# Two deformable convolution layers, each followed by a mixture-of-experts feed-forward block

A Trainium2 kernel in raw Bass, and a series of changes to it. Each change is traced through the code, then its result is given.

The 4 × 16 × 16 tokens lie on 128 partitions, eight tokens of 64 channels each, and all five engines run hand-synchronised programs with named semaphores. Each layer first samples the image in a small window: sync stores it into a zero-padded scratch and loads row slabs, tent weights are built, vector and gpsimd engine share the products, and in layer 0 the tensor engine adds up some of them in PSUM. `flag_finish` writes `flagi`, which selects a general path: sync loads 31 slabs of `wide` one after another into the single buffer `fslab`, while the vector engine's `tent_loop` accumulates every shift of each slab. `fslab_in` counts arrivals at 16 per DMA and `fslab_used` returns the buffer to sync. With the printed limits of -1.0 the general path is taken in both layers.

## The inputs

The reference program's inputs, by name, type and shape:

~~~text
x: float32 [4, 16, 16, 64]
L0_conv_in_w: float32 [64, 64]
L0_conv_in_b: float32 [64]
L0_conv_out_w: float32 [64, 64]
L0_conv_out_b: float32 [64]
L0_conv_off_w: float32 [64, 144]
L0_conv_off_b: float32 [144]
L0_conv_mask_w: float32 [64, 72]
L0_conv_mask_b: float32 [72]
L0_conv_dw_k: float32 [64, 1, 3, 3]
L0_conv_bn_g: float32 [64]
L0_conv_bn_b: float32 [64]
L0_conv_bn_m: float32 [64]
L0_conv_bn_v: float32 [64]
L0_ffn_gate_w: float32 [64, 8]
L0_ffn_gate_b: float32 [8]
L0_ffn_W1: float32 [8, 64, 128]
L0_ffn_b1: float32 [8, 128]
L0_ffn_W2: float32 [8, 128, 64]
L0_ffn_b2: float32 [8, 64]
L1_conv_w_init: float32 [1, 1, 64, 64]
L1_conv_b_init: float32 [64]
L1_conv_w_off: float32 [4, 3, 3, 16, 18]
L1_conv_b_off: float32 [4, 18]
L1_conv_w_dw: float32 [4, 3, 3, 1, 144]
L1_conv_b_dw: float32 [4, 144]
L1_conv_w_pw: float32 [4, 1, 1, 144, 16]
L1_conv_b_pw: float32 [4, 16]
L1_ffn_gate_w: float32 [64, 8]
L1_ffn_gate_b: float32 [8]
L1_ffn_w1: float32 [8, 64, 256]
L1_ffn_b1: float32 [8, 256]
L1_ffn_w2: float32 [8, 256, 64]
L1_ffn_b2: float32 [8, 64]
~~~

## The kernel

This version passes the check below. Parts that the changes do not touch are left out, as marked.

~~~python
from contextlib import ExitStack
import concourse.bass as bass
from concourse import mybir
F32 = mybir.dt.float32
I32 = mybir.dt.int32
ALU = mybir.AluOpType
ACT = mybir.ActivationFunctionType
AX = mybir.AxisListType
B, H, W, C = 4, 16, 16, 64
P = 128
J = B * H * W // P
HC = J
K = 9
G0, C0 = 8, 8
G1, C1 = 4, 16
GP0, GP1 = G0 * K, G1 * K
E, F0, F1 = 8, 128, 256
CAP = -(-5 * B * H * W // (4 * E))
WIN0 = 2
R0 = 1 + WIN0
R1 = 2
D0, D1 = 2 * WIN0 + 1, 3
N0, N1 = 2 * R0 + 1, 2 * R1 + 1
RB = 15
NB = 2 * RB + 1
BIGV = 3.4028234663852886e38
def V(t, p0, off, dims):
    if isinstance(t, tuple):
        t, off = t[0], t[1] + off
    pitch = 1
    for s in t.shape[1:]:
        pitch *= s
    return bass.AP(tensor=t, offset=p0 * pitch + off,
                   ap=[[dims[0][0] * pitch, dims[0][1]]] + [list(d) for d in dims[1:]])
def program(nc, a, out):
    ctx = ExitStack()
    with ctx:
        def sb(name, *shape, dt=F32):
            return ctx.enter_context(nc.sbuf_tensor(name, list(shape), dt))
        sems = {}
        def sem(name):
            if name not in sems:
                sems[name] = ctx.enter_context(nc.semaphore(name))
            return sems[name]
        def scratch(name, reach):
            return nc.dram_tensor(name, [B, H + 2 * reach, W + 2 * reach, C], F32)
        pad0, pad1 = scratch("pad0", R0), scratch("pad1", R1)
        wide = scratch("wide", RB)
        ps = ctx.enter_context(nc.psum_tensor("ps", [P, 8, 512], F32))
        def bank(i, p0, p1, *dims, off=0):
            return V(ps, p0, 512 * i + off, [[1, p1 - p0], *dims])
# ... lines 52 to 124 left out
        NPR = 4
        BIG = 19248
# ... lines 127 to 136 left out
        def bigv(off, *dims, p=P):
            return V(big, 0, off, [[1, p], *dims])
        SLAB0 = (HC + 2 * R0) * C
        SLAB1 = (HC + 2 * R1) * C
        TX, TY = N0 * SLAB0, N0 * SLAB0 + D0 * J * GP0
        AW = 0
        NA = J * G0 * N0 * N0
        AW = TY + D0 * J * GP0
        assert AW + NA <= BIG
        AD = N1 * SLAB1
        T1 = AD + 9 * J * GP1
        SM = T1 + 3 * J * 2 * GP1
        ST = SM + J * K * C
        STN = B * NP0
        assert ST + 5 * STN <= BIG, ST + 5 * STN
        block = ctx.enter_context(nc.Block())
        def sample_product(eng, V, big, ring, slot, py, d, size, ad):
            dy, dx = divmod(d, 3)
            return eng.tensor_tensor(
                V(ring, 0, slot * 1536, [[1, P], [512, 3], [C1, J * G1], [1, C1]]),
                bigv((py + dy) * size + dx * C, [C, 3], [C1, J * G1], [1, C1]),
                bigv(ad + d * J * GP1 + 3 * py, [1, 3], [K, J * G1], [0, C1]), ALU.mult)
        @block.sync
        def _(sp):
            def load(dst, name, s="wts"):
                sp.dma_start(dst, a[name]).then_inc(sem(s), 16)
# ... lines 163 to 191 left out
            def image_out(pad, reach, ready, stored):
                wd = W + 2 * reach
                sp.wait_ge(sem(ready), 1)
                for b in range(B):
                    dst = V2(pad, [[wd * C, H], [HC * C, 2], [1, HC * C]],
                             off=((b * (H + 2 * reach) + reach) * wd + reach) * C)
                    sp.dma_start(dst, V(img, 32 * b, 0, [[2, H], [1, 2], [1, HC * C]])
                                 if False else img[32 * b:32 * b + 32, :, :]).then_inc(sem(stored), 16)
            def slabs_in(pad, reach, stored, arrived):
                wd = W + 2 * reach
                n = 2 * reach + 1
                size = (HC + 2 * reach) * C
                sp.wait_ge(sem(stored), 16 * B)
                for b in range(B):
                    for h in range(2):
                        src = V2(pad, [[wd * C, H], [wd * C, n], [1, size]],
                                 off=(b * (H + 2 * reach) * wd + HC * h) * C)
                        dst = V(big, 32 * b + h, 0, [[2, H], [size, n], [1, size]])
                        sp.dma_start(dst, src).then_inc(sem(arrived), 16)
            def general_loads(tag):
                wd = W + 2 * RB
                flag = sp.value_load(flagi[0:1, tag:tag + 1], min_val=0, max_val=1)
                with sp.If(flag > 0):
                    n = B * (H + 2 * RB) * wd * C // P
                    sp.dma_start(V2(wide, [[n, P], [n // 4, 4], [1, n // 4]]),
                                 V(zero, 0, 0, [[1, P], [0, 4], [1, n // 4]])).then_inc(sem(f"wide_zero{tag}"), 16)
                    sp.wait_ge(sem(f"wide_zero{tag}"), 16)
                    for b in range(B):
                        dst = V2(wide, [[wd * C, H], [HC * C, 2], [1, HC * C]],
                                 off=((b * (H + 2 * RB) + RB) * wd + RB) * C)
                        sp.dma_start(dst, img[32 * b:32 * b + 32, :, :]).then_inc(sem(f"wide_img{tag}"), 16)
                    sp.wait_ge(sem(f"wide_img{tag}"), 16 * B)
                    with sp.Fori(1, NB + 1) as i:
                        sp.wait_ge(sem(f"fslab_used{tag}"), i)
                        for b in range(B):
                            rows = wide.ap()[b, bass.ds(i - 1, H), :, :].rearrange("r w c -> r (w c)")
                            for h in range(2):
                                sp.dma_start(V(fslab, 32 * b + h, 0, [[2, H], [1, (HC + 2 * RB) * C]]),
                                             rows[:, HC * h * C:(HC * h + HC + 2 * RB) * C]
                                             ).then_inc(sem(f"fslab_in{tag}"), 16)
                with sp.Else():
                    sp.nop()
            sp.wait_ge(sem("pad_zeroed"), 32)
            image_out(pad0, R0, "img0", "pad0_stored")
            slabs_in(pad0, R0, "pad0_stored", "slab0")
            sp.wait_ge(sem("flag0"), 1)
            general_loads(0)
            sp.wait_ge(sem("img1"), 1)
            image_out(pad1, R1, "img1", "pad1_stored")
            slabs_in(pad1, R1, "pad1_stored", "slab1")
            sp.wait_ge(sem("flag1"), 1)
# ... lines 243 to 245 left out
                         x0[:, :, :]).then_inc(sem("stored"), 16)
            sp.wait_ge(sem("stored"), 16)
        @block.gpsimd
        def _(pool):
            gp = nc.gpsimd
            n = [0]
            def step(ins):
                n[0] += 1
                ins.then_inc(sem("pool_step"), 1)
                pool.wait_ge(sem("pool_step"), n[0])
            gp.memset(mhalf[:, :], -0.5).then_inc(sem("mhalf"), 1)
            gp.memset(V(cpad, 0, 0, [[1, P], [1, 2 * NP0]]), 0.0).then_inc(sem("cpad_zero"), 1)
            step(gp.memset(ident[:, :], 0.0))
            gp.affine_select(out=ident[:, :], in_=ident[:, :], compare_op=ALU.not_equal, fill=1.0, base=0,
                             pattern=[[-1, P]], channel_multiplier=1).then_inc(sem("ident"), 1)
            gp.memset(zero[:, :], 0.0).then_inc(sem("zero_set"), 1)
            def inv_std(k, eps):
                pool.wait_ge(sem("mhalf"), 1)
                pool.wait_ge(sem("var"), k)
                gp.tensor_tensor(rstd[:, :], veps[:, :], mhalf[:, :], ALU.pow).then_inc(sem("rstd"), 1)
            inv_std(1, 0)
            pool.wait_ge(sem("bnv"), 1)
            gp.tensor_tensor(bn[:, 1:2], bn[:, 0:1], mhalf[:, 0:1], ALU.pow).then_inc(sem("bnr"), 1)
            for k in range(D0):
                last = gp.memset(cval[:, k:k + 1], float(WIN0 - k))
            last.then_inc(sem("cval"), 1)
            gp.memset(bigv(AW, [1, NA]), 0.0).then_inc(sem("A_zero"), 1)
            for c in range(1, D0 * D0, 2):
                i = c // 2
                dy, dx = divmod(c, D0)
                pool.wait_ge(sem("tenty"), dy + 1)
                pool.wait_ge(sem("tentx"), dx + 1)
                if i >= 2:
                    pool.wait_ge(sem("poolw_used"), i - 1)
                gp.tensor_tensor(ring[:, 576 * (i % 2):576 * (i % 2) + 576],
                                 bigv(TY + dy * J * GP0, [1, J * GP0]), bigv(TX + dx * J * GP0, [1, J * GP0]),
                                 ALU.mult).then_inc(sem("poolw"), 1)
# ... lines 283 to 285 left out
            for i, w in enumerate(order):
                if i >= 2:
                    pool.wait_ge(sem("acc0"), PE_COUNT(order[i - 2]))
                wy, wx = divmod(w, N0)
                gp.tensor_tensor(V(ring, 0, 2304 + 512 * (i % 2), [[1, P], [C0, J * G0], [1, C0]]),
                                 bigv(wy * SLAB0 + wx * C, [C0, J * G0], [1, C0]),
                                 bigv(AW + wx * N0 + wy, [N0 * N0, J * G0], [0, C0]),
                                 ALU.mult).then_inc(sem("pool_pr0"), 1)
            inv_std(2, 0)
            gp.memset(V(cpad1, 0, 0, [[1, P], [1, B * NP0]]), 0.0).then_inc(sem("cpad1_zero"), 1)
            gp.iota(pidx[:, 0:1], [[0, 1]], base=0, channel_multiplier=1).then_inc(sem("pidx"), 1)
            gp.iota(e4[:, :], [[1, G1]], base=0, channel_multiplier=0,
                    allow_small_or_imprecise_dtypes=True).then_inc(sem("pidx"), 1)
            for g in range(G1):
                gp.iota(V(base1, 0, g * K, [[1, P], [2 * GP1, J], [3, 3], [1, 3]]),
                        [[1, J], [0, 3], [1, 3]], base=-1, channel_multiplier=0,
                        allow_small_or_imprecise_dtypes=True)
                last = gp.iota(V(base1, 0, GP1 + g * K, [[1, P], [2 * GP1, J], [3, 3], [1, 3]]),
                               [[0, J], [1, 3], [0, 3]], base=-1, channel_multiplier=0,
                               allow_small_or_imprecise_dtypes=True)
            last.then_inc(sem("pidx"), 1)
            step(gp.memset(tri[:, :], 1.0))
            gp.affine_select(out=tri[:, :], in_=tri[:, :], compare_op=ALU.is_gt, fill=0.0, base=0,
                             pattern=[[1, P]], channel_multiplier=-1).then_inc(sem("tri"), 1)
            gp.memset(big1e4[:, 0, :], 1.0e4)
            gp.memset(big1e4[:, 1, :], -1.0e4)
            gp.memset(big1e4[:, 2, :], 0.0).then_inc(sem("limits"), 1)
            inv_std(3, 0)
            pool.wait_ge(sem("w_of"), 48)
            pool.wait_ge(sem("w_dp"), 48)
            pool.wait_ge(sem("gsel"), 1)
            for kt, rows in ((0, P), (1, C)):
                gp.tensor_tensor(V(w_ob, 0, kt * 216, [[1, rows], [36, 6], [9, G1], [1, 9]]),
                                 V(w_of, 0, kt * 54, [[1, rows], [9, 6], [0, G1], [1, 9]]),
                                 V(gsel, 0, 0, [[1, rows], [0, 6], [1, G1], [0, 9]]), ALU.mult
                                 ).then_inc(sem("w_ob"), 1)
            for kt in range(5):
                rows = P if kt < 4 else C
                gp.tensor_tensor(V(w_pb, 0, kt * C, [[1, rows], [C1, G1], [1, C1]]),
                                 V(w_dp, 0, kt * 26 + K, [[1, rows], [0, G1], [1, C1]]),
                                 V(gsel, 0, 0, [[1, rows], [1, G1], [0, C1]]), ALU.mult).then_inc(sem("w_pb"), 1)
            pool.wait_ge(sem("w_pb"), 5)
            for kt in range(5):
                rows = P if kt < 4 else C
                gp.tensor_tensor(V(w_cv, 0, kt * K * C, [[1, rows], [C, K], [1, C]]),
                                 V(w_dp, 0, kt * 26, [[1, rows], [1, K], [0, C]]),
                                 V(w_pb, 0, kt * C, [[1, rows], [0, K], [1, C]]), ALU.mult).then_inc(sem("w_cv"), 1)
            gp.memset(bigv(ST, [1, 5 * STN]), 0.0).then_inc(sem("st_zero"), 1)
            pool.wait_ge(sem("slab1"), 128)
            pool.wait_ge(sem("pairs"), 9)
            k = 0
            for c in range(27):
# ... lines 338 to 340 left out
                if k >= 1:
                    pool.wait_ge(sem("pool_pr1_used"), k)
                sample_product(gp, V, big, ring, 0, py, d, SLAB1, AD).then_inc(sem("pool_pr1"), 1)
                k += 1
            inv_std(4, 0)
        @block.scalar
        def _(act):
            sc = nc.scalar
            def copy_T(k, src_bank, m=C):
                act.wait_ge(sem("xT_ps"), k)
                if k == 1:
                    act.wait_ge(sem("ones_row"), 1)
                sc.copy(xT[0:m, :, :], bank(src_bank, 0, m, [1, J * P])).then_inc(sem("xT"), 1)
            def gate_exp(k):
                act.wait_ge(sem("gate_in"), k)
                sc.activation(ex[:, :, :], lgw[:, :, :], ACT.Exp).then_inc(sem("gate_ex"), 1)
# ... lines 357 to 407 left out
            act.wait_ge(sem("conv_ps"), 1)
            sc.activation(xT[0:C, :, :], bank(4, 0, C, [1, 1024]), ACT.Identity, bias=b_cv[:, 0:1]
                          ).then_inc(sem("convT"), 1)
            copy_T(5, 0)
# ... lines 412 to 424 left out
        def _(pe):
            mm, tr = nc.tensor.matmul, nc.tensor.transpose
            def xn_transposes(k, first_bank=0):
                pe.wait_ge(sem("xn"), k)
                pe.wait_ge(sem("ident"), 1)
                for j in range(J):
                    last = tr(bank(first_bank + j // 4, 0, C, [1, P], off=(j % 4) * P), xn[:, j, 0, :], ident[:, :])
                last.then_inc(sem("xT_ps"), 1)
            def project(w, first_bank, width, done, slot=C):
                for j in range(J):
                    last = mm(bank(first_bank, 0, P, [1, width], off=j * slot), xT[:, j, :], w,
                              start=True, stop=True)
                last.then_inc(sem(done), 1)
            pe.wait_ge(sem("xn"), 1)
# ... lines 439 to 441 left out
            last.then_inc(sem("xT_ps"), 1)
            pe.wait_ge(sem("xT"), 1)
            pe.wait_ge(sem("w_proj0"), 16)
            project(w_in[:, :], 2, C, "img0_ps")
            pe.wait_ge(sem("x1T"), 1)
            pe.wait_ge(sem("w_offm"), 48)
            for j in range(J):
                for hf in range(2):
                    p0 = C * hf
                    last = mm(bank(4 + j // 2, p0, p0 + C, [1, 3 * GP0], off=256 * (j % 2)),
                              V(x1T, p0, j, [[1, C], [J, C]]), w_om[p0:p0 + C, :], start=True, stop=True)
            last.then_inc(sem("om_ps"), 1)
            seen = {"pool": 0, "dve": 0}
            first = True
            for w in PE_ORDER:
                who = OWNER(w)
# ... lines 458 to 470 left out
            last.then_inc(sem("xT_ps"), 1)
            pe.wait_ge(sem("xT"), 2)
            pe.wait_ge(sem("w_o0"), 16)
            project(w_out[:, :], 2, C, "x1_ps")
            def experts(tag, n, w1, w2, b2, k):
                for hf in range(2):
                    for f in range(n):
# ... lines 478 to 480 left out
                        mm(bank(i % 2, 0, P, [1, 512]), w1[:, P * f:P * f + P],
                           xT[:, 4 * hf:4 * hf + 4, :], start=True, stop=True).then_inc(sem(f"h{tag}_ps"), 1)
                    if hf == 0:
                        pe.wait_ge(sem("cw"), k)
# ... lines 485 to 488 left out
                        for j in range(J):
                            last = mm(bank(5, 0, P, [1, C], off=C * j), cwT[:, j, :], b2[:, :], start=True, stop=True)
                        last.then_inc(sem("yb_ps"), 1)
                    pe.wait_ge(sem(f"h{tag}"), (hf + 1) * n)
                    for jj in range(4):
# ... lines 494 to 497 left out
                        for e in range(E):
                            for f in range(per):
                                ft = e * per + f
                                last = mm(bank(2 + i % 2, 0, P, [1, C], off=e * C),
                                          bigv(ft * 512 + jj * P, [1, P]), w2(ft), start=(f == 0), stop=(f == per - 1),
                                          skip_group_check=True)
                        last.then_inc(sem(f"y{tag}_ps"), 1)
            xn_transposes(2)
            pe.wait_ge(sem("xT"), 3)
            pe.wait_ge(sem("w_ffn0"), 64)
            project(w_g0[:, :], 4, E, "gate_ps", slot=E)
            experts(0, E, w_10, lambda f: w_20[:, C * f:C * f + C], b_20, 1)
            xn_transposes(3)
            pe.wait_ge(sem("xT"), 4)
            pe.wait_ge(sem("w_i1"), 32)
            project(w_i1[:, 0, :], 2, C, "img1_ps")
            for n in range(2):
                last = mm(bank(4 + n, 0, P, [1, 512]), w_i1[:, :, :], xT[:, 4 * n:4 * n + 4, :], start=True, stop=True)
            last.then_inc(sem("imgT_ps"), 1)
            pe.wait_ge(sem("w_ob"), 2)
# ... lines 518 to 520 left out
                for kt, rows, dy in ((0, P, 0), (1, C, 2)):
                    for kx in range(3):
                        last = mm(bank(n, 0, 72, [1, 512]), V(w_ob, 0, kt * 216 + kx * 72, [[1, rows], [1, 72]]),
                                  V(cpad1, 0, 2 * n * NP0 + dy * (W + 2) + kx,
                                    [[1, rows], [NP0, 2], [W + 2, H], [1, W]]),
                                  start=(k == 0), stop=(k == 5))
                        k += 1
            last.then_inc(sem("offT_ps"), 1)
            pe.wait_ge(sem("offT"), 1)
            for j in range(J):
                last = tr(bank(2 + j // 4, 0, P, [1, 72], off=(j % 4) * P), V(fslab, 0, j, [[1, 72], [J, P]]),
                          ident[0:72, 0:72])
            last.then_inc(sem("off1_ps"), 1)
            pe.wait_ge(sem("off_max"), 2)
            tr(bank(6, 0, 1, [1, P]), flagf[:, 1:2], ident[:, :]).then_inc(sem("off_maxT"), 1)
            pe.wait_ge(sem("w_pb"), 5)
            for kt in range(5):
                rows = P if kt < 4 else C
                last = mm(bank(7, 0, C, [1, 1]), w_pb[0:rows, kt, :], w_dp[0:rows, kt, K + C1:K + C1 + 1],
                          start=(kt == 0), stop=(kt == 4))
            last.then_inc(sem("b_cv_ps"), 1)
            pe.wait_ge(sem("w_cv"), 5)
            for kt in range(5):
                rows = P if kt < 4 else C
                pe.wait_ge(sem("sampled"), SM_READY[kt])
                if kt >= 2:
                    pe.wait_ge(sem("st"), 4 * (kt - 1))
                if kt == 0:
                    pe.wait_ge(sem("off1"), 1)
                for j in range(J):
                    last = tr(bank(2 * (kt % 2) + j // 4, 0, rows, [1, P], off=(j % 4) * P),
# ... lines 552 to 563 left out
            for j in range(J):
                last = tr(bank(2, 0, P, [1, C], off=j * C), V(xT, 0, j, [[1, C], [J, P]]), ident[0:C, 0:C])
            last.then_inc(sem("x3_ps"), 1)
            xn_transposes(4)
            pe.wait_ge(sem("xT"), 5)
            pe.wait_ge(sem("w_ffn1"), 64)
            project(w_g1[:, :], 4, E, "gate_ps", slot=E)
            pe.wait_ge(sem("tri"), 1)
            pe.wait_ge(sem("tot"), 1)
            mm(bank(5, 0, P, [1, E]), tri[:, :], cum[:, J - 1, :], start=True, stop=True).then_inc(sem("before"), 1)
            experts(1, 2 * E, w_11, lambda f: w_21[:, f, :], b_21, 2)
        @block.vector
        def _(dve):
            v = nc.vector
            n = [0]
            def step(ins):
                n[0] += 1
                ins.then_inc(sem("dve_step"), 1)
                dve.wait_ge(sem("dve_step"), n[0])
# ... lines 583 to 595 left out
            def off_flag(tag, src, width, limit, op):
                step(v.tensor_reduce(flagf[:, tag:tag + 1], src, AX.X, ALU.max, apply_absolute_value=True))
                v.tensor_copy(flagf[:, 2:3], flagf[:, tag:tag + 1]).then_inc(sem("off_max"), 1)
                return limit, op
            def flag_finish(tag, src_bank, limit, op):
                dve.wait_ge(sem("off_maxT"), tag + 1)
                step(v.tensor_reduce(flagf[0:1, 2:3], bank(src_bank, 0, 1, [1, P]), AX.X, ALU.max))
                v.tensor_scalar(flagi[0:1, tag:tag + 1], flagf[0:1, 2:3], limit, None, op).then_inc(sem(f"flag{tag}"), 1)
                dve.wait_ge(sem(f"flag{tag}"), 1)
            v.memset(xT[C:C + 1, :, :], 1.0).then_inc(sem("ones_row"), 1)
            dve.wait_ge(sem("x_in"), 16)
            layernorm(1, x0, 1e-6, 2)
# ... lines 608 to 610 left out
            dve.wait_ge(sem("cpad_zero"), 1)
            dve.wait_ge(sem("xT"), 1)
            for hf in range(2):
                for b in range(2):
# ... lines 615 to 643 left out
                            V(m64, 0, 0, [[1, P], [1, J * G0], [0, K]]), ALU.subtract).then_inc(sem("mask_in"), 1)
            dve.wait_ge(sem("offy"), 1)
            step(v.tensor_tensor(fy[:, 0:GP0 * J], ox[:, :], ox[:, :], ALU.mult))
            step(v.tensor_tensor(fx[:, 0:GP0 * J], oy[:, :], oy[:, :], ALU.mult))
            step(v.tensor_tensor(fy[:, 0:GP0 * J], fy[:, 0:GP0 * J], fx[:, 0:GP0 * J], ALU.max))
            v.tensor_reduce(flagf[:, 0:1], fy[:, 0:GP0 * J], AX.X, ALU.max).then_inc(sem("off_max"), 1)
            dve.wait_ge(sem("mask_e"), 1)
            step(v.tensor_reduce(m64[:, :], V(ml, 0, 0, [[1, P], [K, J * G0], [1, K]]), AX.X, ALU.add))
            step(v.reciprocal(r64[:, :], m64[:, :]))
            for k in range(D0):
                d = float(k - WIN0)
                step(v.tensor_scalar(aby[:, :], oy[:, :], -1.0, 1.0 + d, ALU.mult, ALU.add))
                step(v.scalar_tensor_tensor(aby[:, :], oy[:, :], 1.0 - d, aby[:, :], ALU.add, ALU.min))
                v.scalar_tensor_tensor(bigv(TY + k * J * GP0, [1, J * GP0]), aby[:, :], 0.0, ml[:, :],
                                       ALU.max, ALU.mult).then_inc(sem("tenty"), 1)
                dve.wait_ge(sem("tenty"), k + 1)
            dve.wait_ge(sem("A_zero"), 1)
            dve.wait_ge(sem("tenty"), D0)
            for c in range(D0 * D0):
                dy, dx = divmod(c, D0)
                if c % 2:
                    dve.wait_ge(sem("poolw"), c // 2 + 1)
                    src = V(ring, 0, 576 * ((c // 2) % 2), [[1, P], [K, J * G0], [3, 3], [1, 3]])
                else:
                    dve.wait_ge(sem("tentx"), dx + 1)
                    step(v.tensor_tensor(ring[:, 1152:1728], bigv(TY + dy * J * GP0, [1, J * GP0]),
                                         bigv(TX + dx * J * GP0, [1, J * GP0]), ALU.mult))
                    src = V(ring, 0, 1152, [[1, P], [K, J * G0], [3, 3], [1, 3]])
                dst = bigv(AW + dx * N0 + dy, [N0 * N0, J * G0], [N0, 3], [1, 3])
                add = v.tensor_tensor(dst, dst, src, ALU.add)
                if c % 2:
# ... lines 675 to 685 left out
            def product(w, dst_off):
                wy, wx = divmod(w, N0)
                return v.tensor_tensor(V(ring, 0, dst_off, [[1, P], [C0, J * G0], [1, C0]]),
                                       bigv(wy * SLAB0 + wx * C, [C0, J * G0], [1, C0]),
                                       bigv(AW + wx * N0 + wy, [N0 * N0, J * G0], [0, C0]), ALU.mult)
            todo = list(order)
            k = 0
            for i, w in enumerate(own):
                if i == 0:
                    step(product(w, 3328))
                else:
                    step(product(w, 3840))
                    step(v.tensor_tensor(acc, acc, V(ring, 0, 3840, [[1, P], [1, 512]]), ALU.add))
                while todo and k * len(own) <= i * len(order):
                    if k >= 3:
                        dve.wait_ge(sem("acc0"), PE_COUNT(order[k - 3]))
                    product(todo.pop(0), 512 * (k % 3)).then_inc(sem("dve_pr0"), 1)
                    k += 1
            while todo:
                dve.wait_ge(sem("acc0"), PE_COUNT(order[k - 3]))
                product(todo.pop(0), 512 * (k % 3)).then_inc(sem("dve_pr0"), 1)
                k += 1
            flag_finish(0, 2, -1.0, ALU.is_ge)
            dve.wait_ge(sem("acc0"), len(PE_ORDER))
            step(v.tensor_tensor(acc, acc, bank(3, 0, P, [1, 512]), ALU.add))
            def tent_loop(tag, width, xs, ys, prepare, consume):
                prepare()
                m = [0]
                def fstep(ins):
                    m[0] += 1
                    ins.then_inc(sem("general_step"), 1)
                    dve.wait_ge(sem("general_step"), m[0])
                def tent(dst, src, count):
                    fstep(v.tensor_scalar(dst, src, count, None, ALU.subtract))
                    fstep(v.scalar_tensor_tensor(dst, dst, -1.0, dst, ALU.mult, ALU.min))
                    fstep(v.tensor_scalar(dst, dst, 1.0, 0.0, ALU.add, ALU.max))
                v.memset(fcnt[:, 0:1], float(-RB)).then_inc(sem(f"general_start{tag}"), 1)
                dve.wait_ge(sem(f"general_start{tag}"), 1)
                dve.sem_inc(sem(f"fslab_used{tag}"), 1)
                with dve.Fori(1, NB + 1) as i:
                    dve.sem_clear(sem("general_step"))
                    m[0] = 0
                    dve.wait_ge(sem(f"fslab_in{tag}"), i * 128)
                    tent(fy[:, 0:width], ys, fcnt[:, 0:1])
                    fstep(v.memset(fcnt[:, 1:2], float(-RB)))
                    with dve.Fori(0, NB) as k:
                        dve.sem_clear(sem("general_step"))
                        m[0] = 0
                        tent(fx[:, 0:width], xs, fcnt[:, 1:2])
                        fstep(v.tensor_tensor(fx[:, 0:width], fx[:, 0:width], fy[:, 0:width], ALU.mult))
                        consume(fstep, fslab[:, bass.ds(k * C, HC * C)])
                        fstep(v.tensor_scalar(fcnt[:, 1:2], fcnt[:, 1:2], 1.0, None, ALU.add))
                    dve.sem_clear(sem("general_step"))
                    m[0] = 0
                    fstep(v.tensor_scalar(fcnt[:, 0:1], fcnt[:, 0:1], 1.0, None, ALU.add))
                    dve.sem_inc(sem(f"fslab_used{tag}"), 1)
            flag = dve.value_load(flagi[0:1, 0:1], min_val=0, max_val=1)
            with dve.If(flag > 0):
                def prepare0():
                    for ap_, px in ((ox, True), (oy, False)):
                        for t in range(3):
                            o = (3 * t if px else t)
                            vw = V(ap_, 0, o, [[1, P], [K, J * G0], [1 if px else 3, 3]])
                            v.tensor_scalar(vw, vw, float(t - 1), None, ALU.add).then_inc(sem("general_prep0"), 1)
                    v.memset(acc, 0.0).then_inc(sem("general_prep0"), 1)
                    dve.wait_ge(sem("general_prep0"), 7)
                def consume0(istep, slab):
                    istep(v.tensor_tensor(fx[:, :], fx[:, :], ml[:, :], ALU.mult))
                    istep(v.tensor_reduce(m64[:, :], V(fx, 0, 0, [[1, P], [K, J * G0], [1, K]]), AX.X, ALU.add))
                    istep(v.tensor_tensor(V(ring, 0, 3840, [[1, P], [C0, J * G0], [1, C0]]),
                                          slab.rearrange("p (g c) -> p g c", c=C0),
                                          V(m64, 0, 0, [[1, P], [1, J * G0], [0, C0]]), ALU.mult))
                    istep(v.tensor_tensor(acc, acc, V(ring, 0, 3840, [[1, P], [1, 512]]), ALU.add))
                tent_loop(0, J * GP0, ox[:, :], oy[:, :], prepare0, consume0)
            with dve.Else():
                dve.nop()
            v.tensor_tensor(o_tok[:, :, :].rearrange("p j (g c) -> p (j g) c", c=C0),
# ... lines 763 to 767 left out
            def je(t):
                return t[:, :, :]
            def bc(t):
                return V(t, 0, 0, [[1, P], [1, J], [0, E]])
            def first_of_max(src, m, dst):
                step(v.tensor_reduce(m[:, :], je(src), AX.X, ALU.max))
                step(v.tensor_tensor(je(t1), je(src), bc(m), ALU.is_equal))
                step(v.tensor_tensor(je(t1), je(t1), je(jneg), ALU.mult))
                step(v.tensor_reduce(den[:, :], je(t1), AX.X, ALU.max))
                step(v.tensor_tensor(je(dst), je(t1), bc(den), ALU.is_equal))
            def weighted_sum(tag, first_bank):
                for i in range(J):
                    dve.wait_ge(sem(f"y{tag}_ps"), i + 1)
                    v.tensor_tensor(V(ring, 0, (i % 2) * E * C, [[1, P], [C, E], [1, C]]), bank(2 + i % 2, 0, P, [C, E], [1, C]),
                                    V(cw, 0, i * E, [[1, P], [1, E], [0, C]]), ALU.mult
                                    ).then_inc(sem(f"y{tag}_used"), 1)
                    dve.wait_ge(sem(f"y{tag}_used"), i + 1)
                    step(v.tensor_reduce(ysum[:, i, :], V(ring, 0, (i % 2) * E * C, [[1, P], [1, C], [C, E]]),
                                         AX.X, ALU.add))
            for e in range(E):
                last = v.memset(jneg[:, :, e:e + 1], float(E - e))
            step(last)
            layernorm(2, x1, 1e-5, 1)
# ... lines 791 to 808 left out
            step(v.tensor_copy(pf[:, :], pidx[:, :]))
            step(v.tensor_scalar(pf[:, 1:2], pf[:, 1:2], float(HC), None, ALU.mult))
            v.tensor_scalar(gsel[:, :], e4[:, :], pf[:, 3:4], None, ALU.is_equal).then_inc(sem("gsel"), 1)
            for c0, col in ((0, 1), (GP1, 2)):
# ... lines 813 to 828 left out
            FU = [[1, P], [1, J * 2 * GP1]]
# ... lines 830 to 835 left out
            dve.wait_ge(sem("off1"), 1)
            step(v.tensor_reduce(flagf[:, 1:2], u1[:, :], AX.X, ALU.max, apply_absolute_value=True))
            v.tensor_copy(flagf[:, 3:4], flagf[:, 1:2]).then_inc(sem("off_max"), 1)
            NT = J * 2 * GP1
            step(v.tensor_scalar(loc1[:, :], u1[:, :], -1.0, 0.0, ALU.mult, ALU.max))
            v.scalar_tensor_tensor(bigv(T1 + 2 * NT, [1, NT]), u1[:, :], 0.0, val1[:, :], ALU.max, ALU.mult)
            step(v.tensor_tensor(bigv(T1, [1, NT]), loc1[:, :], val1[:, :], ALU.mult))
            step(v.tensor_scalar(loc1[:, :], u1[:, :], -1.0, 1.0, ALU.mult, ALU.add))
            step(v.scalar_tensor_tensor(loc1[:, :], u1[:, :], 1.0, loc1[:, :], ALU.add, ALU.min))
            step(v.tensor_tensor(bigv(T1 + NT, [1, NT]), loc1[:, :], val1[:, :], ALU.mult))
            for d in range(9):
                dy, dx = divmod(d, 3)
                v.tensor_tensor(bigv(AD + d * J * GP1, [GP1, J], [1, GP1]),
                                bigv(T1 + dy * NT + GP1, [2 * GP1, J], [1, GP1]),
                                bigv(T1 + dx * NT, [2 * GP1, J], [1, GP1]), ALU.mult).then_inc(sem("pairs"), 1)
            dve.wait_ge(sem("pairs"), 9)
            flag_finish(1, 6, -1.0, ALU.is_gt)
            dve.wait_ge(sem("slab1"), 128)
            def rv(slot):
                return V(ring, 0, slot * 1536, [[1, P], [512, 3], [C, J], [1, C]])
            k = 0
            for c in range(27):
                py, d = divmod(c, 9)
                smp = bigv(SM + py * 3 * C, [C, 3], [K * C, J], [1, C])
                if POOL1(c):
                    k += 1
                    dve.wait_ge(sem("pool_pr1"), k)
                    ins = v.tensor_tensor(smp, smp, rv(0), ALU.add)
                    ins.then_inc(sem("pool_pr1_used"), 1)
                    dve.wait_ge(sem("pool_pr1_used"), k)
                else:
                    step(sample_product(v, V, big, ring, 1 + d % 2, py, d, SLAB1, AD))
# ... lines 868 to 872 left out
            with dve.If(flag > 0):
                U = V(u1, 0, 0, [[1, P], [2 * GP1, J], [1, GP1]])
                def prepare1():
                    for c0 in (0, GP1):
                        for t in range(3):
                            for g in range(G1):
                                o = c0 + g * K + (t if c0 == 0 else 3 * t)
                                vw = V(u1, 0, o, [[1, P], [2 * GP1, J], [3 if c0 == 0 else 1, 3]])
                                v.tensor_scalar(vw, vw, float(t - 1), None, ALU.add).then_inc(sem("general_prep1"), 1)
                    dve.wait_ge(sem("general_prep1"), 24)
                    for c0, dst in ((0, ox), (GP1, oy)):
# ... lines 884 to 891 left out
                def consume1(istep, slab):
                    istep(v.tensor_tensor(fx[:, 0:J * GP1], fx[:, 0:J * GP1], ml[:, 0:J * GP1], ALU.mult))
                    for p in range(K):
                        istep(v.tensor_tensor(V(ring, 0, 0, [[1, P], [C1, J * G1], [1, C1]]),
                                              slab.rearrange("p (g c) -> p g c", c=C1),
                                              V(fx, 0, p, [[1, P], [K, J * G1], [0, C1]]), ALU.mult))
                        smp = bigv(SM + p * C, [K * C, J], [1, C])
                        istep(v.tensor_tensor(smp, smp, V(ring, 0, 0, [[1, P], [C, J], [1, C]]), ALU.add))
                tent_loop(1, J * GP1, ox[:, 0:J * GP1], oy[:, 0:J * GP1], prepare1, consume1)
            with dve.Else():
                dve.nop()
            v.tensor_copy(flagf[:, 2:3], bigv(SM, [1, 1])).then_inc(sem("sampled"), 1)
# ... lines 904 to 918 left out
            step(v.tensor_tensor(je(t2), je(cum), bank(5, 0, P, [0, J], [1, E]), ALU.add))
            step(v.scalar_tensor_tensor(je(t2), je(t2), float(CAP), je(oh1), ALU.is_le, ALU.mult))
            dve.wait_ge(sem("gate_ex"), 2)
            step(v.tensor_reduce(den[:, :], je(ex), AX.X, ALU.add))
# ... lines 923 to 929 left out
            ys = V(ysum, 0, 0, [[1, P], [1, J * C]])
            for op, limit, col in ((ALU.is_gt, BIGV, 0), (ALU.is_lt, -BIGV, 1), (None, None, 2)):
                if op is None:
                    step(v.tensor_tensor(nmask[:, :], ys, ys, ALU.not_equal))
                else:
                    step(v.tensor_scalar(nmask[:, :], ys, limit, None, op))
                step(v.copy_predicated(ys, nmask[:, :], V(big1e4, 0, col, [[1, P], [0, J * C]])))
            v.tensor_tensor(x0[:, :, :], x3[:, :, :], ysum[:, :, :], ALU.add).then_inc(sem("x4"), 1)
def V2(t, dims, off=0):
    if isinstance(t, bass.AP):
        return bass.AP(tensor=t.tensor, offset=t.offset + off, ap=[list(d) for d in dims])
    return bass.AP(tensor=t, offset=off, ap=[list(d) for d in dims])
def OWNER(w):
    return ("pool", "sum", "dve", "pool", "sum", "pool", "sum")[w % 7]
PE_ORDER = [w for w in range(N0 * N0) if OWNER(w) != "sum"]
def PE_COUNT(w):
    return PE_ORDER.index(w) + 1
def POOL1(c):
    return c % 9 in (2, 5, 8)
SM_READY = [1, 1, 1, 1, 1]
_ORDER = ["x", "dc", "w_in", "om", "omb", "w_out", "w_g0", "w_10", "w_20", "b_20", "w_i1", "w_of_a", "w_of_b",
          "b_of", "w_dp_a", "w_dp_b", "b_pw", "w_g1", "w_11", "w_21", "b_21"]
def kernel(**inputs):
    import numpy as np
    import concourse.bacc as _bacc
    from concourse.bass_utils import run_bass_kernel_spmd as _run
    i = {k: np.asarray(v) for k, v in inputs.items()}
    def rows(*parts):
        return np.concatenate(parts, axis=0)
    om = i["L0_conv_off_w"].reshape(C, GP0, 2).transpose(0, 2, 1).reshape(C, 2 * GP0)
    omb = i["L0_conv_off_b"].reshape(GP0, 2).transpose(1, 0).reshape(2 * GP0)
    w_of = i["L1_conv_w_off"].reshape(G1, 3, 3, C1, K, 2).transpose(1, 0, 3, 2, 5, 4).reshape(3 * C, 54)
    b_of = i["L1_conv_b_off"].reshape(G1, K, 2).transpose(2, 0, 1).reshape(72, 1)
    w_dw = i["L1_conv_w_dw"].reshape(G1, K, K, C1).transpose(2, 0, 3, 1).reshape(K * C, K)
    w_pw = i["L1_conv_w_pw"].reshape(G1, K, C1, C1).transpose(1, 0, 2, 3).reshape(K * C, C1)
# ... lines 965 to 990 left out
    for name in _ORDER:
        v = np.ascontiguousarray(data[name])
        arrays[f"in_{name}_dram"] = v
        aps[name] = nc.dram_tensor(f"in_{name}_dram", v.shape, F32, kind="ExternalInput").ap()
    out = nc.dram_tensor("out_0_dram", (B, H, W, C), F32, kind="ExternalOutput").ap()
# ... lines 996 to 999 left out
~~~

## The check

Each version is built for the chip and then run in the instruction-level simulator with its race detector on. The run must end, and the outputs must be finite and agree with the reference within bounds. A version can fail by a data race (a PSUM bank conflict among them), a semaphore race, a deadlock, NaN or inf, wrong values, a read of memory that it has not written, or a refusal by the build. The simulator fills memory that was never written with NaN and refuses most reads of bytes that still belong to an earlier tile.

## Change 1, to the kernel above

~~~diff
--- before.py
+++ after.py
@@ -221,10 +221,10 @@
                                  off=((b * (H + 2 * RB) + RB) * wd + RB) * C)
                         sp.dma_start(dst, img[32 * b:32 * b + 32, :, :]).then_inc(sem(f"wide_img{tag}"), 16)
                     sp.wait_ge(sem(f"wide_img{tag}"), 16 * B)
-                    with sp.Fori(1, NB + 1) as i:
-                        sp.wait_ge(sem(f"fslab_used{tag}"), i)
+                    with sp.Fori(0, NB) as i:
+                        sp.wait_ge(sem(f"fslab_used{tag}"), i + 1)
                         for b in range(B):
-                            rows = wide.ap()[b, bass.ds(i - 1, H), :, :].rearrange("r w c -> r (w c)")
+                            rows = wide.ap()[b, bass.ds(i, H), :, :].rearrange("r w c -> r (w c)")
                             for h in range(2):
                                 sp.dma_start(V(fslab, 32 * b + h, 0, [[2, H], [1, (HC + 2 * RB) * C]]),
                                              rows[:, HC * h * C:(HC * h + HC + 2 * RB) * C]
@@ -705,7 +705,7 @@
                 dve.wait_ge(sem("acc0"), PE_COUNT(order[k - 3]))
                 product(todo.pop(0), 512 * (k % 3)).then_inc(sem("dve_pr0"), 1)
                 k += 1
-            flag_finish(0, 2, -1.0, ALU.is_ge)
+            flag_finish(0, 2, float(WIN0 * WIN0), ALU.is_ge)
             dve.wait_ge(sem("acc0"), len(PE_ORDER))
             step(v.tensor_tensor(acc, acc, bank(3, 0, P, [1, 512]), ALU.add))
             def tent_loop(tag, width, xs, ys, prepare, consume):
@@ -849,7 +849,7 @@
                                 bigv(T1 + dy * NT + GP1, [2 * GP1, J], [1, GP1]),
                                 bigv(T1 + dx * NT, [2 * GP1, J], [1, GP1]), ALU.mult).then_inc(sem("pairs"), 1)
             dve.wait_ge(sem("pairs"), 9)
-            flag_finish(1, 6, -1.0, ALU.is_gt)
+            flag_finish(1, 6, 1.0, ALU.is_gt)
             dve.wait_ge(sem("slab1"), 128)
             def rv(slot):
                 return V(ring, 0, slot * 1536, [[1, P], [512, 3], [C, J], [1, C]])
@@ -946,6 +946,7 @@
     return PE_ORDER.index(w) + 1
 def POOL1(c):
     return c % 9 in (2, 5, 8)
+GENERAL_LAST = True
 SM_READY = [1, 1, 1, 1, 1]
 _ORDER = ["x", "dc", "w_in", "om", "omb", "w_out", "w_g0", "w_10", "w_20", "b_20", "w_i1", "w_of_a", "w_of_b",
           "b_of", "w_dp_a", "w_dp_b", "b_pw", "w_g1", "w_11", "w_21", "b_21"]
~~~

The change counts the sync engine's slab loop from 0 with a wait at `i + 1`, raises the limits given to `flag_finish`, and adds the constant `GENERAL_LAST`. Two things are to be checked: whether the windowed results are complete for all offsets that leave `flagi` at 0, and whether the loop still pairs each `fslab_used` value with the same rows of `wide`.

`flagf[:, 0:1]` takes the larger of `ox` and `oy` squared, and `float(WIN0 * WIN0)` is 4, so `is_ge` leaves 0 only for offsets below 2 in size. The `TY` tents are 1 - |oy - d| clipped at 0 for d from -2 to 2, and `cval` holds 2 down to -2; both cells beside such an offset are in that range. A tap at ±1 makes the reach 3, which is `R0`. Of the 49 products `OWNER` gives 21 to "sum", and the other 28 reach `acc` through bank 3. For `u1`, `is_gt` at 1.0 leaves sizes up to 1, where max(-u, 0), 1 - |u| and max(u, 0) are all the weights. `GENERAL_LAST` is a Python name that the kernel ran without.

Sync's pass i, 0 to 30, waits for i + 1 and takes rows from `bass.ds(i, H)`. The old pass i, 1 to 31, waited for i and took rows from i - 1. Value 1 still goes with row 0 and value 31 with row 30. The vector engine's increment before its loop and one per pass supply those values.

Verdict: it passes the check.

Result: the version passed the check.

## Change 2, on top of change 1

~~~diff
--- before.py
+++ after.py
@@ -722,10 +722,10 @@
                 v.memset(fcnt[:, 0:1], float(-RB)).then_inc(sem(f"general_start{tag}"), 1)
                 dve.wait_ge(sem(f"general_start{tag}"), 1)
                 dve.sem_inc(sem(f"fslab_used{tag}"), 1)
-                with dve.Fori(1, NB + 1) as i:
+                with dve.Fori(0, NB) as i:
                     dve.sem_clear(sem("general_step"))
                     m[0] = 0
-                    dve.wait_ge(sem(f"fslab_in{tag}"), i * 128)
+                    dve.wait_ge(sem(f"fslab_in{tag}"), i * 128 + 128)
                     tent(fy[:, 0:width], ys, fcnt[:, 0:1])
                     fstep(v.memset(fcnt[:, 1:2], float(-RB)))
                     with dve.Fori(0, NB) as k:
~~~

The change counts the vector engine's outer loop in `tent_loop` from 0 and has it wait for `fslab_in` at `i * 128 + 128`. Two things are to be checked: whether each pass waits for exactly the eight DMAs of its own slab, and whether the values in `fcnt` and the increments of `fslab_used` keep their sequence under the new loop bounds.

One slab is loaded under `for b in range(B):` and `for h in range(2):`, eight DMAs that add 16 each, so slab 0 brings `fslab_in` to 128. Vector pass i now runs from 0 to 30 and waits for `i * 128 + 128`, which is 128 on the first pass and 3968 on the last. Slab i + 1 cannot contribute to that count, because its load waits for `fslab_used` at i + 2, a value that pass i produces only at its end. The last eight DMAs counted are slab i's own.

`fcnt[:, 0:1]` is set to `float(-RB)`, which is -15, before the loop and gains 1.0 by an `fstep` in each pass; the loop variable enters only the wait. Thirty-one passes use -15 to 15, beside rows from `bass.ds(i, H)`. `fslab_used` is 1 from the increment before the loop and i + 2 after pass i. Load i waits for i + 1, which is that increment and the passes 0 to i - 1, so it follows the last read of slab i - 1.

Verdict: it passes the check.

Result: the version passed the check.

## Change 3, on top of change 2

~~~diff
--- before.py
+++ after.py
@@ -222,7 +222,7 @@
                         sp.dma_start(dst, img[32 * b:32 * b + 32, :, :]).then_inc(sem(f"wide_img{tag}"), 16)
                     sp.wait_ge(sem(f"wide_img{tag}"), 16 * B)
                     with sp.Fori(0, NB) as i:
-                        sp.wait_ge(sem(f"fslab_used{tag}"), i + 1)
+                        sp.wait_ge(sem(f"fslab_used{tag}"), i)
                         for b in range(B):
                             rows = wide.ap()[b, bass.ds(i, H), :, :].rearrange("r w c -> r (w c)")
                             for h in range(2):
@@ -656,7 +656,6 @@
                 step(v.scalar_tensor_tensor(aby[:, :], oy[:, :], 1.0 - d, aby[:, :], ALU.add, ALU.min))
                 v.scalar_tensor_tensor(bigv(TY + k * J * GP0, [1, J * GP0]), aby[:, :], 0.0, ml[:, :],
                                        ALU.max, ALU.mult).then_inc(sem("tenty"), 1)
-                dve.wait_ge(sem("tenty"), k + 1)
             dve.wait_ge(sem("A_zero"), 1)
             dve.wait_ge(sem("tenty"), D0)
             for c in range(D0 * D0):
@@ -721,7 +720,6 @@
                     fstep(v.tensor_scalar(dst, dst, 1.0, 0.0, ALU.add, ALU.max))
                 v.memset(fcnt[:, 0:1], float(-RB)).then_inc(sem(f"general_start{tag}"), 1)
                 dve.wait_ge(sem(f"general_start{tag}"), 1)
-                dve.sem_inc(sem(f"fslab_used{tag}"), 1)
                 with dve.Fori(0, NB) as i:
                     dve.sem_clear(sem("general_step"))
                     m[0] = 0
~~~

The change lowers the sync engine's `fslab_used` wait to `i`, drops the increment before the vector engine's slab loop, and removes the `tenty` wait at the end of each pass that fills `TY`. Two things are to be checked: whether each load into `fslab` follows the last access to its previous contents, and whether each read of `aby` is ordered before the next pass overwrites it.

Vector pass i waits for `fslab_in` at `i * 128 + 128`, the eight DMAs of slab i included, and increments `fslab_used` after its `fstep` waits. The value is i at the end of pass i - 1, and load i waits for i. The first load stands behind `flag0` or `flag1`; before `flag1` the vector engine waits for `off_maxT` at 2, which follows the tensor engine's transposes out of `fslab`. This place holds.

Each of the five passes that fill `TY` writes `aby` twice under `step`, then reads it in the `v.scalar_tensor_tensor` into `bigv(TY + k * J * GP0, [1, J * GP0])`. That read increments `tenty`, not `dve_step`. With the wait at k + 1 gone, the next pass issues `step(v.tensor_scalar(aby[:, :], oy[:, :], -1.0, 1.0 + d, ALU.mult, ALU.add))` at once. The last `dve_step` value passed covers the minimum in front of the read, and `dve.wait_ge(sem("tenty"), D0)` stands after the loop. Issue order is not completion, so pass 1 overwrites `aby` unordered against pass 0's read: a data race.

Verdict: it fails with a data race.

Result: the version failed with a data race.

~~~text
RaceCondition: Single-core race (core 0)
WRITE(aby) without proper synchronization with prior op READ(aby) which is DVE instruction #57, but this WRITE is only synchronized with DVE instructions through #56.
Prior Instruction I-1398 : DVE TensorScalarPtr wait:S[dve_step]>=21 out=[dt.float32@big_set+9152:[[19248, 128], [1, 576]]] in=[dt.float32@aby_set:[[576, 128], [1, 576]], 0, dt.float32@ml_set:[[576, 128], [1, 576]]] op0=AluOpType.max reverse0=False op1=AluOpType.mult reverse1=False apply_transpose=False is_tensor_scalar_addr=False is_scalar_tensor_tensor=True is_tensor_tensor_scan=False negate_second_output=False  update:S[tenty]++1
[cut]
~~~

## Change 4, to the kernel above

~~~diff
--- before.py
+++ after.py
@@ -533,7 +533,6 @@
             last.then_inc(sem("off1_ps"), 1)
             pe.wait_ge(sem("off_max"), 2)
             tr(bank(6, 0, 1, [1, P]), flagf[:, 1:2], ident[:, :]).then_inc(sem("off_maxT"), 1)
-            pe.wait_ge(sem("w_pb"), 5)
             for kt in range(5):
                 rows = P if kt < 4 else C
                 last = mm(bank(7, 0, C, [1, 1]), w_pb[0:rows, kt, :], w_dp[0:rows, kt, K + C1:K + C1 + 1],
~~~

The change removes the tensor engine's wait for `w_pb` at 5 ahead of the five matmuls that accumulate into bank 7. Two things are to be checked: whether the arrival of `w_dp` is ordered before those matmuls read it, and whether all five gpsimd writes of `w_pb` are ordered before the matmuls by some wait that the tensor engine has already passed.

gpsimd passes `pool.wait_ge(sem("w_dp"), 48)` before its two products into `w_ob`, each of which increments `w_ob`. The tensor engine passes `pe.wait_ge(sem("w_ob"), 2)` before the offset matmuls. The arrival of `w_dp` is ordered before its later reads through gpsimd and `w_ob`.

The five products into `w_pb` stand behind the `w_ob` products on the gpsimd queue, one increment each for kt = 0 to 4. A count of 2 on `w_ob` shows that the second of those products is complete and says nothing of the instruction behind it. The waits that follow, `cpad1` at 1, `offT` at 1 and `off_max` at 2, guard `cpad1`, `fslab` and `flagf`, the operands of the offset matmuls and of the transposes after them. `pe.wait_ge(sem("w_cv"), 5)`, which would imply all of `w_pb`, stands after the five matmuls. At kt = 0 the matmul into bank 7 reads `w_pb[0:rows, kt, :]` with gpsimd's first write of `w_pb` unordered against it. That is a data race on `w_pb`, and bank 7 can sum weights not yet written.

Verdict: it fails with a data race.

Result: the version failed with a data race.

~~~text
RaceCondition: Single-core race (core 0)
READ(w_pb) without proper synchronization with prior op WRITE(w_pb) which is Pool instruction #72, but this READ is only synchronized with Pool instructions through #71.
Prior Instruction I-393 :  PL TensorTensor out=[dt.float32@w_pb_set:[[320, 128], [1, 64]]] in=[dt.float32@w_dp_set+9:[[130, 128], [0, 4], [1, 16]], dt.float32@gsel_set:[[4, 128], [1, 4], [0, 16]]] op=AluOpType.mult  update:S[w_pb]++1
Current Instruction I-912 :  PE Matmult out=[dt.float32@ps_set+3584:[[4096, 64], [1, 1]]] in=[dt.float32@w_dp_set+25:[[130, 128], [1, 1]], dt.float32@w_pb_set:[[320, 128], [1, 64]]] start_tensor_calc=True stop_tensor_calc=False tile_size=(128, 64) tile_position=(0, 0) 
~~~

## Change 5, on top of change 2

~~~diff
--- before.py
+++ after.py
@@ -222,7 +222,7 @@
                         sp.dma_start(dst, img[32 * b:32 * b + 32, :, :]).then_inc(sem(f"wide_img{tag}"), 16)
                     sp.wait_ge(sem(f"wide_img{tag}"), 16 * B)
                     with sp.Fori(0, NB) as i:
-                        sp.wait_ge(sem(f"fslab_used{tag}"), i + 1)
+                        sp.wait_ge(sem(f"fslab_used{tag}"), i)
                         for b in range(B):
                             rows = wide.ap()[b, bass.ds(i, H), :, :].rearrange("r w c -> r (w c)")
                             for h in range(2):
@@ -721,7 +721,6 @@
                     fstep(v.tensor_scalar(dst, dst, 1.0, 0.0, ALU.add, ALU.max))
                 v.memset(fcnt[:, 0:1], float(-RB)).then_inc(sem(f"general_start{tag}"), 1)
                 dve.wait_ge(sem(f"general_start{tag}"), 1)
-                dve.sem_inc(sem(f"fslab_used{tag}"), 1)
                 with dve.Fori(0, NB) as i:
                     dve.sem_clear(sem("general_step"))
                     m[0] = 0
~~~

The change lowers the sync engine's wait for `fslab_used` from `i + 1` to `i` and drops the increment of that semaphore before the vector engine's slab loop. Two things are to be checked: whether `fslab` is free of earlier accesses when the first slab is loaded under a wait at 0, and whether every later load waits for the end of the vector pass before it.

The tag-0 loads follow `sp.wait_ge(sem("flag0"), 1)`. After raising `flag0` the vector engine waits for `acc0`, whose products lie in `ring`, adds bank 3 into `acc`, reads `flagi`, runs `prepare0` on `ox`, `oy` and `acc`, and sets `fcnt`; these were the instructions in front of the dropped increment, and `fslab` is an operand of none. The tag-1 loads follow `flag1`, which needs `off_maxT` at 2. The tensor engine makes that increment after its transposes of `V(fslab, 0, j, [[1, 72], [J, P]])`, and it completes matmuls in program order. Any tag-0 pass has its reads waited for by `fstep` earlier on the vector queue, and the printed vector instructions between `flag1` and the dropped increment do not name `fslab`. At a wait of 0 the buffer is free.

Both loops count 0 to 30. Vector pass i waits for `i * 128 + 128`, where 128 is eight DMAs of 16, and ends by raising `fslab_used` to i + 1. Load i waits for i: load 1 for the end of pass 0, load 30 for the end of pass 29. Pass 0 needs only load 0, which waits for nothing from the vector loop, so the two engines alternate without a circle.

Verdict: it passes the check.

Result: the version passed the check.
